# A change to a kernel

A Trainium2 kernel in Tile for eight cores. Each change is traced through the code before it is run; then its result is given, and at the end why.

## The inputs

From the reference program:

~~~python
kernel_name = 'mk_seq_preln_d2_jaxref_r4_616591'
~~~

The reference program's inputs, by name, type and shape, before any split over the cores:

~~~text
L0_attn_x: bfloat16 [4, 512, 1024]
L0_ffn_W_base: bfloat16 [1024, 1024]
L0_ffn_b_base: bfloat16 [1024]
L0_ffn_W_gate: bfloat16 [8, 1024]
L0_ffn_A: bfloat16 [8, 16, 1024]
L0_ffn_B: bfloat16 [8, 1024, 16]
L1_attn_wq_a: bfloat16 [256, 1024]
L1_attn_q_a_ln_w: bfloat16 [256]
L1_attn_wq_b: bfloat16 [4096, 256]
L1_attn_wkv_a: bfloat16 [128, 1024]
L1_attn_kv_a_ln_w: bfloat16 [64]
L1_attn_wkv_b: bfloat16 [6144, 64]
L1_attn_wo: bfloat16 [1024, 4096]
L1_ffn_W: bfloat16 [1024, 1024]
L1_ffn_b: bfloat16 [1024]
L1_ffn_A: bfloat16 [8, 16, 1024]
L1_ffn_B: bfloat16 [8, 1024, 16]
L1_ffn_router_W: bfloat16 [8, 1024]
L1_ffn_router_b: bfloat16 [8]
~~~

## The kernel

This version passes the check below. Parts that the changes do not touch are left out, as marked.

~~~python
import contextlib
import math
import ml_dtypes
import numpy as np
import concourse.bass as bass
from concourse import mybir
BF = mybir.dt.bfloat16
FH = mybir.dt.float16
F32 = mybir.dt.float32
I32 = mybir.dt.int32
ACT = mybir.ActivationFunctionType
ALU = mybir.AluOpType
AX = mybir.AxisListType
C4 = 11
GROUP = [list(range(8))]
SM_SCALE = 128 ** -0.5 * (0.1 * math.log(128.0) + 1.0) ** 2
W8 = ("core_a", "core_b", "hbm")
def input_shard_spec():
    return {
        "L0_ffn_W_base": (W8, None),
        "L0_ffn_W_gate": (None, W8),
        "L0_ffn_A": (None, None, W8),
# ... lines 23 to 33 left out
def _rope_tables():
    dim, base, factor = 64, 10000.0, 128.0
    def corr(r):
        return dim * math.log(2048 / (r * 2 * math.pi)) / (2 * math.log(base))
    low = max(math.floor(corr(32.0)), 0)
    high = min(math.ceil(corr(1.0)), dim - 1)
    hi = high + 0.001 if low == high else float(high)
    ramp = np.clip((np.arange(dim // 2, dtype=np.float32) - low) / (hi - low), 0.0, 1.0)
    keep = 1.0 - ramp
    extra = 1.0 / base ** (np.arange(0, dim, 2, dtype=np.float32) / dim)
    inv = extra / factor * (1.0 - keep) + extra * keep
    fr = np.outer(np.arange(512, dtype=np.float32), inv)
    emb = np.concatenate([fr, fr], -1)
    return np.cos(emb).astype(np.float32), np.sin(emb).astype(np.float32)
def _tables():
# ... lines 49 to 64 left out
    cb = np.concatenate([np.eye(128), pm, selg.reshape(128, 640)], 1).astype(ml_dtypes.bfloat16)
    m64 = np.zeros((128, 4, 16), np.float32)
    par = np.zeros((128, 128), np.float32)
    for i in range(128):
        h, q = i // 16, i % 16
        m64[i, h // 2, q] = 1.0
        par[i, (h % 2) * 64:(h % 2) * 64 + 64] = 1.0
    ch = np.concatenate([np.eye(128), m64.reshape(128, 64), par], 1).astype(np.float16)
    selr = np.zeros((128, 16), np.float32)
    selr[p, p % 16] = 1.0
    pair = np.zeros((128, 128), np.float32)
    pair[p, p % 64] = 0.5
    pair[p, p % 64 + 64] = 0.5
    noti = np.tile(1.0 - np.eye(4).reshape(1, 16), (128, 1))
    i2 = np.zeros((128, 2), np.float32)
    i2[:2] = np.eye(2)
    cf = np.concatenate([selr, pair, noti, i2], 1).astype(np.float32)
    cos, sin = _rope_tables()
    pf = np.zeros((8, 128, 386), np.float32)
    mk = np.zeros((8, 128, 128), np.float32)
    q = p % 16
    for r in range(8):
        pos = np.tile(8 * np.arange(64) + r, 2)
# ... lines 88 to 101 left out
def kernel(tc, ins, outs):
# ... lines 103 to 106 left out
    cb_d, ch_d, cf_d = nc.inline_tensor(cb_np, "tab_cb"), nc.inline_tensor(ch_np, "tab_ch"), nc.inline_tensor(cf_np, "tab_cf")
    pf_d, mk_d = nc.inline_tensor(pf_np, "tab_pf"), nc.inline_tensor(mk_np, "tab_mk")
    V, S, G, T = nc.vector, nc.scalar, nc.gpsimd, nc.tensor
    def bc(ap, shape):
        return ap.to_broadcast(shape)
    with tc.sbuf_pool(name="keep", bufs=1) as kp, tc.psum_pool(name="ps", bufs=2) as ps, \
            tc.sbuf_pool(name="wk", bufs=2) as wk:
        def ps_s():
            return ps.tile([128, 512], F32, name="s", tag="s", bufs=3)
        def ps_a(shape, dt):
            return ps.tile(shape, dt, name="a", tag="a")
        def ps_o(shape, dt=F32):
            return ps.tile(shape, dt, name="o", tag="o", bufs=1)
        def ps_f(shape, dt=F32):
            return ps.tile(shape, dt, name="f", tag="f", bufs=2)
        def c4(dt, cols, name):
            return wk.tile([128, cols], dt, name=name, tag="c4", bufs=C4)
        gr = kp.tile([128, 1024], F32, name="gr")
        w0 = kp.tile([128, 8, 1288], BF, name="w0")
        qa = kp.tile([128, 8, 448], BF, name="qa")
        wq = kp.tile([128, 8, 2, 768], FH, name="wq")
        wov = kp.tile([128, 8, 2, 1024], FH, name="wov")
        w1 = kp.tile([128, 8, 1288], BF, name="w1")
        kall = kp.tile([128, 2, 8, 128], FH, name="kall")
        rall = kp.tile([2, 2, 8, 8], F32, name="rall")
        e16 = kp.tile([128, 8192], BF, name="e16")
        won = e16[:, 0:4096].rearrange("p (b v) -> p b v", b=8)
        woT = e16[:, 4096:8192].rearrange("p (h d) -> p h d", h=4)
        yall = [e16[:].rearrange("p (r d) -> p r d", r=8),
                wq[:].rearrange("p r a f -> p (r a f)")[:, 0:8192].bitcast(BF).rearrange("p (r d) -> p r d", r=8)]
        kp2 = gr[:].bitcast(FH).rearrange("p (t a k) -> p t a k", t=2, a=8)
        oT = w0[:].rearrange("p r f -> p (r f)")[:, 0:4096].bitcast(FH).rearrange("p (t h k) -> p t h k", t=2, h=16)
        cb = kp.tile([128, 960], BF, name="cb")
        ch = kp.tile([128, 320], FH, name="ch")
        cf = kp.tile([128, 162], F32, name="cf")
        pf = kp.tile([128, 386], F32, name="pf")
        mk = kp.tile([128, 128], BF, name="mk")
        x = kp.tile([128, 2, 1024], F32, name="x")
        idb, pmx, selg = cb[:, 0:128], cb[:, 128:320], cb[:, 320:960].rearrange("p (k c) -> p k c", k=10)
        idh, m64, par = ch[:, 0:128], ch[:, 128:192], ch[:, 192:320]
        selr, pairm, noti, id2 = cf[:, 0:16], cf[:, 16:144], cf[:, 144:160], cf[0:2, 160:162]
        cosq, sinq, cosk, sink, mwt = pf[:, 0:128], pf[:, 128:256], pf[:, 256:320], pf[:, 320:384], pf[:, 384:386]
        def rsqrt(dst, src, eps, k):
            q_ = wk.tile([128, 4, 4], F32, name="rsq", bufs=6)
            v, y, a, z = (q_[:, j, 0:k] for j in range(4))
            V.tensor_scalar(v, src, eps, 256.0, op0=ALU.add, op1=ALU.mult)
            V.tensor_scalar(y.bitcast(I32), v.bitcast(I32), -0.5, 1597463007.0, op0=ALU.mult, op1=ALU.add)
            for src_, dst_, cst in ((y, z, 3.0), (z, dst, 12.0)):
                if k == 1:
                    V.scalar_tensor_tensor(a, v, src_, src_, op0=ALU.mult, op1=ALU.mult)
                else:
                    V.tensor_tensor(a, v, src_, op=ALU.mult)
                    V.tensor_tensor(a, a, src_, op=ALU.mult)
                V.scalar_tensor_tensor(dst_, a, cst, src_, op0=ALU.subtract, op1=ALU.mult)
        with tc.collective(replica_groups=GROUP, sems=13,
                           shared_outs=[t[:] for t in (gr, w0, qa, wq, wov, w1, kall, rall, e16)]) as cc:
            sems = list(cc.sems)
            def bcast(k, dst, src, pat):
                inc = cc.remote_dma_broadcast_einops(dst, src, remote_sem=sems[k], repeat=pat)
                cc.wait_inc(sems[k], inc, acquire=[dst])
            xA = c4(BF, 2048, "xA")[:].rearrange("p (n l) -> p n l", n=4)
            xB = c4(BF, 2048, "xB")[:].rearrange("p (t l) -> p t l", t=2)
            xv = ins["L0_attn_x"].rearrange("b (c r) l -> r c b l", r=8)[bass.ds(pid, 1)].rearrange("o c b l -> (o c) b l")
            for lh in range(2):
                nc.sync.dma_start(out=xA[lh * 64:(lh + 1) * 64], in_=xv[:, :, lh * 512:(lh + 1) * 512])
            nc.scalar.dma_start(out=cf[:], in_=cf_d[:, :])
            nc.scalar.dma_start(out=ch[:], in_=ch_d[:, :])
            nc.scalar.dma_start(out=cb[:], in_=cb_d[:, :])
            n0 = c4(BF, 1664, "n0")
            n1 = c4(BF, 1536, "n1")
            n2_ = c4(BF, 2048, "n2")
            W0n, A0n, B0n, qan, kan = n0[:, 0:1024], n0[:, 1024:1152], n0[:, 1152:1280], n0[:, 1280:1536], n0[:, 1536:1664]
            W1n, A1n, B1n, gn = n1[:, 0:1024], n1[:, 1024:1152], n1[:, 1152:1280], n1[0:8, 1280:1536]
# ... lines 180 to 197 left out
            qw16 = kp.tile([128, 2], BF, name="qw16")
            nc.sync.dma_start(out=qw16[:], in_=ins["L1_attn_q_a_ln_w"].rearrange("(b p) -> p b", p=128))
            nc.sync.dma_start(out=won, in_=ins["L1_attn_wo"].rearrange("(b p) v -> p b v", p=128))
            bia = kp.tile([1, 2, 1024], BF, name="bia")
# ... lines 202 to 205 left out
            kw16 = kp.tile([128, 64], BF, name="kw16")
            nc.sync.dma_start(out=kw16[:], in_=ins["L1_attn_kv_a_ln_w"][:].unsqueeze(0).to_broadcast([128, 64]))
            rb16 = kp.tile([2, 8], BF, name="rb16")
            nc.sync.dma_start(out=rb16[:], in_=ins["L1_ffn_router_b"][:].unsqueeze(0).to_broadcast([2, 8]))
            nc.sync.dma_start(out=W1n, in_=ins["L1_ffn_W"][:, :])
            nc.sync.dma_start(out=A1n, in_=ins["L1_ffn_A"].rearrange("e r d -> (e r) d"))
            nc.sync.dma_start(out=B1n.rearrange("p (e r) -> p e r", e=8), in_=ins["L1_ffn_B"].rearrange("e o r -> o e r"))
            ones = kp.tile([1, 128], BF, name="ones")
            G.memset(ones[:], 1.0)
            lhz = wk.tile([128, 512], BF, name="lhz", tag="pp", bufs=4)
            V.memset(lhz[:], 0.0)
            pz = ps_f([128, 512])
            for _ in range(20):
                T.matmul(pz[:], lhz[:, 0:128], lhz[:], start=True, stop=True, skip_group_check=True)
            warm = kp.tile([1, 1], F32, name="warm")
            G.memset(warm[:], 0.0)
            S.activation(warm[:], warm[:], ACT.Exp)
            early = contextlib.ExitStack()
            early.enter_context(tc.manual_schedule(engines={mybir.EngineType.PE, mybir.EngineType.Pool}))
            st = wk.tile([128, 4, 6], F32, name="st", bufs=1)
            mv = wk.tile([128, 4, 2], F32, name="mv", bufs=1)
            for n in range(4):
                V.bn_stats(st[:, n], xA[:, n])
                V.bn_aggr(mv[:, n], st[:, n])
            me = wk.tile([128, 4, 2], F32, name="me", bufs=1)
            V.tensor_copy(me[:, :, 0], mv[:, :, 0])
            V.tensor_tensor(me[:, :, 1], mv[:, :, 0], mv[:, :, 0], op=ALU.mult)
            V.tensor_tensor(me[:, :, 1], me[:, :, 1], mv[:, :, 1], op=ALU.add)
            pst = ps_o([128, 8])
            T.matmul(pst[:], pairm, me[:].rearrange("p n k -> p (n k)"), start=True, stop=True)
            mr = wk.tile([128, 4, 2], F32, name="mr", bufs=1)
            V.tensor_copy(mr[:], pst[:].rearrange("p (n k) -> p n k", k=2))
            m2 = wk.tile([128, 4], F32, name="m2", bufs=1)
            V.tensor_tensor(m2[:], mr[:, :, 0], mr[:, :, 0], op=ALU.mult)
            V.tensor_tensor(m2[:], mr[:, :, 1], m2[:], op=ALU.subtract)
            rsqrt(mr[:, :, 1], m2[:], 1e-5, 4)
            hA = c4(FH, 2048, "hA")[:].rearrange("p (n l) -> p n l", n=4)
            psg = ps_o([64, 512])
            k = 0
            for n in range(3, -1, -1):
                w = 4 - n
                V.tensor_scalar(hA[:, n], xA[:, n], mr[:, n, 0:1], mr[:, n, 1:2], op0=ALU.subtract, op1=ALU.mult)
                prod = c4(FH, 2048, "prod")[:].rearrange("p (j l) -> p j l", j=4)
                V.tensor_tensor(prod[:, 0:w], bc(hA[:, n:n + 1], [128, w, 512]), hA[:, n:4], op=ALU.mult)
                base = sum(4 - j for j in range(n))
                for j in range(w):
                    T.matmul(psg[:], selg[:, base + j], prod[:, j], start=(k == 0), stop=(k == 9))
                    k += 1
            gs = c4(F32, 1024, "gs")
            S.copy(gs[0:16, 0:512], psg[0:16])
            V.tensor_copy(gs[0:16, 512:1024], psg[32:48])
            bcast(0, gr[:], gs[0:16, :], "R p f -> S (R p) f")
            hT = c4(FH, 2048, "hT")[:].rearrange("p (a j n c) -> p a j n c", a=2, j=4, n=4)
            for j in range(4):
                pt = ps_a([128, 4, 2, 64], FH)
                for n in range(4):
                    T.transpose(pt[:, n].rearrange("p a c -> p (a c)"), hA[:, n, j * 128:(j + 1) * 128], idh)
                S.copy(hT[:, :, j].rearrange("p a n c -> p n a c"), pt[:])
            s1 = c4(BF, 1288, "s1")
# ... lines 265 to 270 left out
            T.transpose(pt[:, 128:256], A0n, idb)
            T.transpose(pt[:, 256:264], gn[:, 0], idb[0:8, 0:8])
            T.transpose(pt[:, 264:272], gn[:, 1], idb[0:8, 0:8])
            V.tensor_copy(s1[:, 1024:1288], pt[:, 0:264])
            bcast(1, w0[:], s1[:, 0:1288], "R p f -> S p R f")
            s5 = c4(BF, 1288, "s5")
            V.tensor_copy(s5[:, 1280:1288], pt[:, 264:272])
            s2 = wk.tile([128, 448], BF, name="s2", tag="pp", bufs=4)
            pt = ps_a([128, 1024], BF)
            for b in range(2):
                T.transpose(pt[:, b * 128:(b + 1) * 128], qan[:, b], idb)
            S.copy(s2[:, 0:256], pt[:, 0:256])
            pk = ps_a([128, 192], F32)
            T.matmul(pk[:], kan, pmx, start=True, stop=True)
            V.tensor_copy(s2[:, 256:448], pk[:])
            bcast(2, qa[:], s2[:], "R p f -> S p R f")
            qw = kp.tile([128, 2], F32, name="qw")
# ... lines 288 to 291 left out
            for lb in range(2):
                pq, pr_ = ps_s(), ps_f([128, 256])
                for h in range(4):
                    lw = qbn[:, h, lb * 128:(lb + 1) * 128]
                    T.matmul(pq[:, h * 128:(h + 1) * 128], lw, qrhs[:, h, 0:128], start=True, stop=True)
                    T.matmul(pr_[:, h * 64:64 + h * 64], lw, qrhs[:, h, 128:192], start=True, stop=True)
                S.activation(s3[:, lb, 0:512], pq[:], ACT.Copy, scale=qw[:, lb:lb + 1])
                V.tensor_scalar(s3[:, lb, 512:768], pr_[:], qw[:, lb:lb + 1], None, op0=ALU.mult)
            bcast(3, wq[:], s3, "R p a f -> S p R a f")
            s4_ = []
            def prep_wov(pr):
                if pr == 0:
                    s4_.append(c4(FH, 2048, "s4")[:].rearrange("p (a f) -> p a f", a=2))
                s4 = s4_[0]
                for hh in range(2):
                    h = pr * 2 + hh
                    pt = ps_a([128, 1024], BF)
                    for b in range(8):
                        T.transpose(pt[:, b * 128:(b + 1) * 128], won[:, b, h * 128:(h + 1) * 128], idb)
                    (V.tensor_copy if h % 2 else S.copy)(woT[:, h], pt[:])
                for half in range(2):
                    po = ps_f([128, 512])
                    for hh in range(2):
                        T.matmul(po[hh * 64:(hh + 1) * 64, :], wvn[:, pr * 2 + hh],
                                 woT[:, pr * 2 + hh, half * 512:(half + 1) * 512], start=True, stop=True)
                    S.copy(s4[:, pr, half * 512:(half + 1) * 512], po[:])
            def prep_w1():
                pt = ps_a([128, 1024], BF)
                for b in range(8):
                    T.transpose(pt[:, b * 128:(b + 1) * 128], W1n[:, b * 128:(b + 1) * 128], idb)
                S.copy(s5[:, 0:1024], pt[:])
                pt = ps_a([128, 1024], BF)
                T.transpose(pt[:, 0:128], B1n, idb)
                T.transpose(pt[:, 128:256], A1n, idb)
                V.tensor_copy(s5[:, 1024:1280], pt[:, 0:256])
# ... lines 327 to 330 left out
            mx = wk.tile([128, 8, 4], F32, name="mx", bufs=1)
            V.tensor_reduce(mx[:], gv, axis=AX.X, op=ALU.max)
            e = wk.tile([128, 2, 8, 16], F32, name="e", bufs=1)
            em = lambda k: e[:, k].rearrange("p b (m n) -> p b m n", m=4)
            en = lambda k: e[:, k].rearrange("p b (m n) -> p b n m", m=4)
            V.tensor_tensor(em(0), pg[:].rearrange("p b (m n) -> p b m n", m=4), bc(mx[:].unsqueeze(2), [128, 8, 4, 4]), op=ALU.subtract)
            S.activation(e[:, 0], e[:, 0], ACT.Exp, scale=1.0 / math.sqrt(512.0))
            se = wk.tile([128, 8, 4], F32, name="se", bufs=1)
            V.tensor_reduce(se[:], en(0), axis=AX.X, op=ALU.add)
            V.reciprocal(se[:], se[:])
            V.tensor_tensor(em(1), em(0), bc(se[:].unsqueeze(2), [128, 8, 4, 4]), op=ALU.mult)
            V.tensor_scalar(e[:, 1, :, 0:16:5], e[:, 1, :, 0:16:5], 1.0, None, op0=ALU.add)
            P2 = wk.tile([128, 8, 16, 2], FH, name="P2", bufs=1)
            for d in range(2):
                V.tensor_copy(P2[:, :, :, d], e[:, 1])
            hTv = hT.rearrange("p a j n c -> p (a j) n c")
            st0 = [wk.tile([128, 2, 6], F32, name="lnst", bufs=4) for _ in range(2)]
            for b2 in range(2):
                pm_ = [ps_s(), ps_s()]
                for t in range(2):
                    T.matmul(pm_[t][:], idb, xB[:, t, b2 * 512:(b2 + 1) * 512], start=True, stop=False, skip_group_check=True)
                for bb in range(4):
                    b = b2 * 4 + bb
                    tmp = wk.tile([128, 1024], FH, name="tmp", tag="pp", bufs=4)
                    (G if b in (2, 5) else V).tensor_tensor(tmp[:].rearrange("p (m n c d) -> p (m n) c d", m=4, n=4, d=2).rearrange("p (m n) c d -> p m n (c d)", m=4).rearrange("p m n (c d) -> p m n c d", d=2),
                                    bc(P2[:, b].rearrange("p (m n) d -> p m n d", m=4).unsqueeze(3), [128, 4, 4, 32, 2]),
                                    bc(hTv[:, b].unsqueeze(2), [128, 4, 4, 64]).rearrange("p m n (c d) -> p m n c d", d=2), op=ALU.mult)
                    tv = tmp[:].rearrange("p (m t k) -> p m t k", m=4, t=2)
                    for t in range(2):
                        for m in range(4):
                            T.matmul(pm_[t][:, bb * 128:(bb + 1) * 128], tv[:, m, t], idh, start=False, stop=(m == 3), skip_group_check=True)
                for t in range(2):
                    V.bn_stats(st0[t][:, b2], pm_[t][:])
                    S.copy(x[:, t, b2 * 512:(b2 + 1) * 512], pm_[t][:])
            def layer_norm_T(t, s_=None, fill=None):
                lt = c4(FH, 2048, "lnh")
                h_, hT_ = lt[:, 0:1024], lt[:, 1024:2048].rearrange("p (b k) -> p b k", b=8)
                if s_ is None:
                    s_ = wk.tile([128, 2, 6], F32, name="lnst", bufs=4)
                    for k_ in range(2):
                        V.bn_stats(s_[:, k_], x[:, t, k_ * 512:(k_ + 1) * 512])
                mv_ = wk.tile([128, 4], F32, name="lnmv", bufs=4)
                V.bn_aggr(mv_[:, 0:2], s_[:])
                rsqrt(mv_[:, 2:3], mv_[:, 1:2], 1e-5, 1)
                V.scalar_tensor_tensor(mv_[:, 3:4], mv_[:, 0:1], -1.0, mv_[:, 2:3], op0=ALU.mult, op1=ALU.mult)
                S.activation(h_[:, 512:1024], x[:, t, 512:1024], ACT.Identity, scale=mv_[:, 2:3], bias=mv_[:, 3:4])
                V.tensor_scalar(h_[:, 0:512], x[:, t, 0:512], mv_[:, 0:1], mv_[:, 2:3], op0=ALU.subtract, op1=ALU.mult)
                if fill is not None:
                    fill()
                pt_ = ps_a([128, 8, 128], FH)
                for b_ in range(8):
                    T.transpose(pt_[:, b_], h_[:, b_ * 128:(b_ + 1) * 128], idh)
                V.tensor_copy(hT_[:, 0:4], pt_[:, 0:4])
                S.copy(hT_[:, 4:8], pt_[:, 4:8])
                return hT_
            def ffn0(t, h1):
                pl = ps_a([128, 136], F32)
                for b in range(8):
                    T.matmul(pl[:], h1[:, b], w0[:, b, 1152:1288], start=(b == 0), stop=(b == 7))
                lg = wk.tile([128, 4, 8], F32, name="lg", bufs=4)
                lg0, m8, ge, rw = (lg[:, j] for j in range(4))
                V.tensor_copy(lg0, pl[:, 128:136])
                V.max(m8, lg0)
                V.tensor_scalar(ge, lg0, m8[:, 1:2], None, op0=ALU.is_ge)
                V.tensor_scalar(lg0, lg0, m8[:, 0:1], None, op0=ALU.subtract)
                S.activation(lg0, lg0, ACT.Exp)
                V.tensor_tensor(rw, lg0, ge, op=ALU.mult)
                sm = wk.tile([128, 1], F32, name="sm", bufs=4)
                V.tensor_reduce(sm[:], rw, axis=AX.X, op=ALU.add)
                V.reciprocal(sm[:], sm[:])
                V.tensor_scalar(rw, rw, sm[:], None, op0=ALU.mult)
                tw = wk.tile([128, 2, 128], FH, name="tw")
                V.tensor_tensor(tw[:, 0].rearrange("p (e r) -> p e r", e=8), pl[:, 0:128].rearrange("p (e r) -> p e r", e=8),
                                bc(rw.unsqueeze(2), [128, 8, 16]), op=ALU.mult)
                pf_ = [ps_s(), ps_s()]
                for half in range(2):
                    o_ = pf_[half][:]
                    for b in range(8):
                        T.matmul(o_, h1[:, b], w0[:, half * 4:half * 4 + 4, b * 128:(b + 1) * 128], start=(b == 0), stop=False)
                    T.matmul(o_, ones[:], bia[:, 0, half * 512:(half + 1) * 512], start=False, stop=False)
                pt = ps_a([128, 128], FH)
                T.transpose(pt[:], tw[:, 0], idh)
                S.copy(tw[:, 1], pt[:])
                for half in range(2):
                    T.matmul(pf_[half][:], tw[:, 1], w0[:, half * 4:half * 4 + 4, 1024:1152], start=False, stop=True)
                for half in range(2):
                    hs = slice(half * 512, (half + 1) * 512)
                    V.tensor_tensor(x[:, t, hs], pf_[half][:], x[:, t, hs], op=ALU.add)
            def latents(t, h2):
                pl = ps_f([128, 448])
                for b in range(8):
                    T.matmul(pl[:], h2[:, b], qa[:, b], start=(b == 0), stop=(b == 7))
                ss = wk.tile([128, 4], F32, name="ss")
                sj = wk.tile([128, 256], FH, name="sj", bufs=1)
                S.activation(sj[:, 0:64], pl[:, 256:320], ACT.Square, scale=1.0 / 8, accum_out=ss[:, 0:1])
                S.activation(sj[:], pl[:, 0:256], ACT.Square, scale=1.0 / 16, accum_out=ss[:, 1:2])
                k1 = wk.tile([128, 2, 64], F32, name="k1", bufs=1)
                V.tensor_tensor(k1[:, 0], pl[:, 320:384], cosk, op=ALU.mult)
                V.tensor_tensor(k1[:, 1], pl[:, 384:448], sink, op=ALU.mult)
                nat = wk.tile([128, 384], FH, name="nat", bufs=1)
                V.tensor_tensor(nat[:, 64:128], k1[:, 0], k1[:, 1], op=ALU.add)
                rsqrt(ss[:, 2:4], ss[:, 0:2], 1e-6, 2)
                V.scalar_tensor_tensor(nat[:, 0:64], pl[:, 256:320], ss[:, 2:3], kw16[:], op0=ALU.mult, op1=ALU.mult)
                S.activation(nat[:, 128:384], pl[:, 0:256], ACT.Copy, scale=ss[:, 3:4])
                lat = wk.tile([128, 3, 128], FH, name="lat")
                pt = ps_a([128, 3, 128], FH)
                for j in range(3):
                    T.transpose(pt[:, j], nat[:, j * 128:(j + 1) * 128], idh)
                V.tensor_copy(lat[:, 0], pt[:, 0])
                bcast(6 + t, kall[:, t], lat[:, 0], "R p f -> S p R f")
                S.copy(lat[:, 1:3], pt[:, 1:3])
                return lat[:, 1:3]
            def queries(t, hg, ql):
                qt = c4(FH, 2048, "qt")
                q = qt[:, 0:1024].rearrange("p (a h q) -> p h a q", a=8, h=8)
# ... lines 446 to 449 left out
                def main_pe(rr):
                    pq = hold[rr] = ps_f([128, 512])
                    for h in range(4):
                        for lb in range(2):
                            T.matmul(pq[:, h * 128:(h + 1) * 128], wq[:, hg * 2 + rr, lb, h * 128:(h + 1) * 128], ql[:, lb], start=(lb == 0), stop=(lb == 1))
                def main_v(rr):
                    V.tensor_tensor(q[:, rr * 4:rr * 4 + 4], v(hold[rr][:], 4), b4(cosq, 4), op=ALU.mult)
                def rot_pe():
                    pq = hold[2] = ps_f([128, 512])
                    for k in range(4):
                        for lb in range(2):
                            T.matmul(pq[:, k * 128:(k + 1) * 128], wq[:, hg * 2 + k // 2, lb, 512 + k % 2 * 128:640 + k % 2 * 128], ql[:, lb], start=(lb == 0), stop=(lb == 1))
                def rot_v():
                    V.tensor_tensor(v(t2, 4), v(hold[2][:], 4), b4(sinq, 4), op=ALU.mult)
                def add(rr):
                    for k in range(2):
                        dst = q[64:128, rr * 4 + k:rr * 4 + 4:2]
                        (G if k else V).tensor_tensor(dst, dst, v(t2[k * 64:(k + 1) * 64, rr * 256:(rr + 1) * 256], 2), op=ALU.add)
                chunks = [[lambda: rot_pe()],
                          [lambda: main_pe(0), lambda: rot_v()],
                          [lambda: main_pe(1), lambda: main_v(0), lambda: add(0)],
                          [lambda: main_v(1), lambda: add(1)]]
                return qt[:, 0:1024].rearrange("p (a k) -> p a k", a=8), chunks
            def values(t):
                ve = c4(FH, 1536, "veo")[:].rearrange("p (a f) -> p a f", a=8)
                G.memset(ve[:, :, 0:64], 0.0)
                G.memset(ve[:, :, 128:192], 0.0)
                V.tensor_copy(kp2[:, t].rearrange("p a (r c) -> p a r c", r=8), kall[:, t].rearrange("p r (a c) -> p a r c", a=8))
                pv_ = ps_a([128, 8, 64], FH)
                for a in range(8):
                    T.transpose(pv_[:, a], kp2[0:64, t, a], idh[0:64, 0:64])
                V.tensor_copy(ve[:, :, 64:128], pv_[:])
                return ve
            class Unit:
                pass
            blocks = [(t, hg) for t in range(2) for hg in range(4)]
            units = []
            for t, hg in blocks:
                for i in range(4):
                    for n in range(2):
                        u = Unit()
                        u.t, u.hg, u.i, u.n, u.w, u.k = t, hg, i, n, 128 * (i + 1), len(units)
                        units.append(u)
            Q, VE, PO, RS = {}, {}, {}, {}
            def st_S(u):
                u.s = ps_s()
                T.matmul(u.s[:, 0:u.w], Q[u.t, u.hg][:, u.n * 4 + u.i], kp2[:, u.t, u.n * 4:u.n * 4 + u.i + 1].rearrange("p a k -> p (a k)"),
                         start=True, stop=False, skip_group_check=True)
                T.matmul(u.s[:, u.w - 128:u.w], idb, mk[:], start=False, stop=True, skip_group_check=True)
            def st_M(u):
                u.mn = wk.tile([128, 1], F32, name="mn", bufs=4)
                V.tensor_reduce(u.mn[:], u.s[:, 0:u.w], axis=AX.X, op=ALU.min)
            def st_E(u):
                if u.i == 0 and u.n == 0:
                    RS[u.t, u.hg] = wk.tile([128, 2, 4], F32, name="rs", bufs=3)
                u.pp = wk.tile([128, 2, 512], FH, name="pp", tag="pp", bufs=4)
                S.activation(u.pp[:, 0, 0:u.w], u.s[:, 0:u.w], ACT.Exp, scale=-1.0, bias=u.mn[:], accum_out=RS[u.t, u.hg][:, u.n, u.i:u.i + 1])
            def st_X(u):
                u.pt = ps_a([128, 4, 128], FH)
                for j in range(u.i + 1):
                    T.transpose(u.pt[:, j], u.pp[:, 0, j * 128:(j + 1) * 128], idh)
            def st_C(u):
                (V.tensor_copy if u.k % 4 == 3 else S.copy)(u.pp[:, 1, 0:u.w], u.pt[:, 0:u.i + 1].rearrange("p j k -> p (j k)"))
            def st_O(u):
                if u.i == 0 and u.n == 0:
                    PO[u.t, u.hg] = ps_o([128, 2, 4, 4, 16])
                po = PO[u.t, u.hg]
                pe = u.pp[:, 1].rearrange("p (j h e q) -> p j e h q", j=4, e=2, q=16)
                for j in range(u.i + 1):
                    T.matmul(po[:, u.n, u.i], VE[u.t][:, u.n * 4 + j, 64:192], pe[:, j, 0], start=(j == 0), stop=False, skip_group_check=True)
                    T.matmul(po[:, u.n, u.i], VE[u.t][:, u.n * 4 + j, 0:128], pe[:, j, 1], start=False, stop=(j == u.i), skip_group_check=True)
            def finish(t, hg):
                rs, hold = RS[t, hg], {}
                def a():
                    nb = hold["nb"] = c4(FH, 2048, "nb")
                    V.reciprocal(rs[:], rs[:])
                    G.tensor_tensor(nb[:, 0:512].rearrange("p (a k) -> p a k", a=8), bc(m64.unsqueeze(1), [128, 8, 64]),
                                    bc(rs[:].rearrange("p n i -> p (n i)").unsqueeze(2), [128, 8, 64]), op=ALU.mult)
                    S.copy(nb[:, 1024:2048].bitcast(F32), PO[t, hg][:].rearrange("p n i h q -> p (n i h q)"))
                def b():
                    pn = hold["pn"] = ps_a([128, 512], F32)
                    T.matmul(pn[:], par, hold["nb"][:, 0:512], start=True, stop=True)
                def c():
                    V.tensor_tensor(oT[:, t, hg * 4:hg * 4 + 4].rearrange("p h (a q) -> p a h q", a=8),
                                    hold["nb"][:, 1024:2048].bitcast(F32).rearrange("p (a h q) -> p a h q", a=8, h=4),
                                    hold["pn"][:].rearrange("p (a h q) -> p a h q", a=8, h=4), op=ALU.mult)
                return a, b, c
            def project(t, p0, p1):
                for half in range(2):
                    hs = slice(half * 512, (half + 1) * 512)
                    pw = ps_f([128, 512])
                    for g in range(p0, p1, 4):
                        for pr in range(g, g + 4):
                            T.matmul(pw[:], oT[:, t, pr], wov[:, pr // 2, pr % 2, hs], start=(pr == p0), stop=(pr == p1 - 1))
                        yield
                    V.tensor_tensor(x[:, t, hs], pw[:], x[:, t, hs], op=ALU.add)
                    yield
            def ffn1(t):
                lt = c4(FH, 2048, "lnh")
                h_, h3 = lt[:, 0:1024], lt[:, 1024:2048].rearrange("p (b k) -> p b k", b=8)
                s_ = wk.tile([128, 2, 6], F32, name="lnst", bufs=4)
                for k_ in range(2):
                    V.bn_stats(s_[:, k_], x[:, t, k_ * 512:(k_ + 1) * 512])
                mv_ = wk.tile([128, 4], F32, name="lnmv", bufs=4)
# ... lines 554 to 572 left out
                lg3 = wk.tile([128, 8], F32, name="lg3")
# ... lines 574 to 576 left out
                rsd = wk.tile([2, 8], F32, name="rsd")
# ... lines 578 to 583 left out
                tS = wk.tile([128, 128], F32, name="tS", bufs=1)
# ... lines 585 to 595 left out
                rl = wk.tile([2, 10], F32, name="rl")
# ... lines 597 to 603 left out
                rx = wk.tile([2, 8, 16], F32, name="rx")
# ... lines 605 to 608 left out
                rwt = wk.tile([128, 2], F32, name="rwt")
                V.tensor_copy(rwt[:], prw[:])
                tT = wk.tile([128, 2, 64], FH, name="tT")
# ... lines 612 to 620 left out
            def store(t, y):
# ... lines 622 to 625 left out
                else:
                    for half in range(2):
                        hs = slice(half * 512, (half + 1) * 512)
                        bcast(11 + half, yall[1][:, :, hs], y[:, hs], "R p f -> S p R f")
                    for half in range(2):
                        hs = slice(half * 512, (half + 1) * 512)
                        for n in range(2):
                            nc.sync.dma_start(out=ov[1, n, :, :, hs], in_=yall[1][n * 64:(n + 1) * 64, :, hs])
            h10 = layer_norm_T(0, st0[0], lambda: prep_wov(0))
            h11 = layer_norm_T(1, st0[1])
            ffn0(0, h10)
            ffn0(1, h11)
            ql = [latents(0, layer_norm_T(0, fill=lambda: prep_wov(1)))]
            ql.append(latents(1, layer_norm_T(1, fill=prep_w1)))
            early.close()
            bcast(4, wov[:], s4_[0], "R p a f -> S p R a f")
            bcast(5, w1[:], s5[:, 0:1288], "R p f -> S p R f")
            ET = mybir.EngineType
            with tc.manual_schedule(engines={ET.Pool}):
# ... lines 645 to 650 left out
                for b, (t, hg) in enumerate(blocks[1:]):
                    nxt, ch_ = None, None
                    def start(t=t, hg=hg, b=b):
                        Q[t, hg], ch2 = queries(t, hg, ql[t])
                        for j, c_ in enumerate(ch2):
                            work[b * 8 + 2 + j] += c_
                    work[b * 8 + 1].append(start)
                work[20].append(lambda: VE.__setitem__(1, values(1)))
                def chain():
                    yield from project(0, 0, 16)
                    yield from ffn1(0)
# ... lines 662 to 689 left out
~~~

## The check

Each version is built for the chip and then run in the instruction-level simulator with its race detector on. The run must end, and the outputs must be finite and agree with the reference within bounds. A version can fail by a data race, a semaphore race, a deadlock, NaN or inf, wrong values, a read of memory that it has not written, or a refusal by the build. The simulator fills memory that was never written with NaN and refuses most reads of bytes that still belong to an earlier tile. Tile gives a tile its slot at its first write; tiles of one tag take their slots in the order in which the code first writes them, while other ready work may be reordered; a deadlock over slots is found when the kernel is built. The race detector takes semaphore waits and drains, with what follows from them, as order. Queue order serves between TensorE's matmuls and transposes, except in the row-tile case below; on another engine it does not order a compute instruction's write after an earlier compute instruction's read, whatever the distance. It also counts as data races, when nothing orders them, two engines on one PSUM bank and 32-partition quadrant, reads included; two matmuls from different row tiles of one tiling mode into one bank and quadrant; and two Pool instructions in which different Q7 cores both read or both write the same 16 partitions, the cores being counted from each operand's start partition. A wait on an engine's compute instruction covers its earlier compute instructions. Most reads of SBUF or PSUM bytes last written under another tensor's name are refused, padding included.

## Change 1, to the kernel above

~~~diff
--- before.py
+++ after.py
@@ -69,16 +69,15 @@
         h, q = i // 16, i % 16
         m64[i, h // 2, q] = 1.0
         par[i, (h % 2) * 64:(h % 2) * 64 + 64] = 1.0
-    ch = np.concatenate([np.eye(128), m64.reshape(128, 64), par], 1).astype(np.float16)
     selr = np.zeros((128, 16), np.float32)
     selr[p, p % 16] = 1.0
+    ch = np.concatenate([np.eye(128), m64.reshape(128, 64), par, selr], 1).astype(np.float16)
     pair = np.zeros((128, 128), np.float32)
     pair[p, p % 64] = 0.5
     pair[p, p % 64 + 64] = 0.5
-    noti = np.tile(1.0 - np.eye(4).reshape(1, 16), (128, 1))
     i2 = np.zeros((128, 2), np.float32)
     i2[:2] = np.eye(2)
-    cf = np.concatenate([selr, pair, noti, i2], 1).astype(np.float32)
+    cf = np.concatenate([pair, i2], 1).astype(np.float32)
     cos, sin = _rope_tables()
     pf = np.zeros((8, 128, 386), np.float32)
     mk = np.zeros((8, 128, 128), np.float32)
@@ -121,7 +120,7 @@
             return ps.tile(shape, dt, name="f", tag="f", bufs=2)
         def c4(dt, cols, name):
             return wk.tile([128, cols], dt, name=name, tag="c4", bufs=C4)
-        gr = kp.tile([128, 1024], F32, name="gr")
+        gr = kp.tile([128, 1024], FH, name="gr")
         w0 = kp.tile([128, 8, 1288], BF, name="w0")
         qa = kp.tile([128, 8, 448], BF, name="qa")
         wq = kp.tile([128, 8, 2, 768], FH, name="wq")
@@ -134,17 +133,17 @@
         woT = e16[:, 4096:8192].rearrange("p (h d) -> p h d", h=4)
         yall = [e16[:].rearrange("p (r d) -> p r d", r=8),
                 wq[:].rearrange("p r a f -> p (r a f)")[:, 0:8192].bitcast(BF).rearrange("p (r d) -> p r d", r=8)]
-        kp2 = gr[:].bitcast(FH).rearrange("p (t a k) -> p t a k", t=2, a=8)
+        kp2 = [gr[:].rearrange("p (a k) -> p a k", a=8), w0[:].rearrange("p r f -> p (r f)")[:, 4096:5120].bitcast(FH).rearrange("p (a k) -> p a k", a=8)]
         oT = w0[:].rearrange("p r f -> p (r f)")[:, 0:4096].bitcast(FH).rearrange("p (t h k) -> p t h k", t=2, h=16)
         cb = kp.tile([128, 960], BF, name="cb")
-        ch = kp.tile([128, 320], FH, name="ch")
-        cf = kp.tile([128, 162], F32, name="cf")
+        ch = kp.tile([128, 336], FH, name="ch")
+        cf = kp.tile([128, 130], F32, name="cf")
         pf = kp.tile([128, 386], F32, name="pf")
         mk = kp.tile([128, 128], BF, name="mk")
         x = kp.tile([128, 2, 1024], F32, name="x")
         idb, pmx, selg = cb[:, 0:128], cb[:, 128:320], cb[:, 320:960].rearrange("p (k c) -> p k c", k=10)
         idh, m64, par = ch[:, 0:128], ch[:, 128:192], ch[:, 192:320]
-        selr, pairm, noti, id2 = cf[:, 0:16], cf[:, 16:144], cf[:, 144:160], cf[0:2, 160:162]
+        selr, pairm, id2 = ch[:, 320:336], cf[:, 0:128], cf[0:2, 128:130]
         cosq, sinq, cosk, sink, mwt = pf[:, 0:128], pf[:, 128:256], pf[:, 256:320], pf[:, 320:384], pf[:, 384:386]
         def rsqrt(dst, src, eps, k):
             q_ = wk.tile([128, 4, 4], F32, name="rsq", bufs=6)
@@ -170,8 +169,8 @@
             for lh in range(2):
                 nc.sync.dma_start(out=xA[lh * 64:(lh + 1) * 64], in_=xv[:, :, lh * 512:(lh + 1) * 512])
             nc.scalar.dma_start(out=cf[:], in_=cf_d[:, :])
-            nc.scalar.dma_start(out=ch[:], in_=ch_d[:, :])
-            nc.scalar.dma_start(out=cb[:], in_=cb_d[:, :])
+            nc.sync.dma_start(out=cb[:], in_=cb_d[:, :])
+            nc.sync.dma_start(out=ch[:], in_=ch_d[:, :])
             n0 = c4(BF, 1664, "n0")
             n1 = c4(BF, 1536, "n1")
             n2_ = c4(BF, 2048, "n2")
@@ -212,11 +211,13 @@
             nc.sync.dma_start(out=B1n.rearrange("p (e r) -> p e r", e=8), in_=ins["L1_ffn_B"].rearrange("e o r -> o e r"))
             ones = kp.tile([1, 128], BF, name="ones")
             G.memset(ones[:], 1.0)
-            lhz = wk.tile([128, 512], BF, name="lhz", tag="pp", bufs=4)
-            V.memset(lhz[:], 0.0)
-            pz = ps_f([128, 512])
-            for _ in range(20):
-                T.matmul(pz[:], lhz[:, 0:128], lhz[:], start=True, stop=True, skip_group_check=True)
+            lhz = kall[:].rearrange("p t r k -> p (t r k)")[:, 0:512]
+            V.memset(lhz, 0.0)
+            def keep_warm(n, src):
+                pz = ps_f([128, 512])
+                for _ in range(n):
+                    T.matmul(pz[:], src[:, 0:128], src, start=True, stop=True, skip_group_check=True)
+            keep_warm(22, lhz)
             warm = kp.tile([1, 1], F32, name="warm")
             G.memset(warm[:], 0.0)
             S.activation(warm[:], warm[:], ACT.Exp)
@@ -224,13 +225,16 @@
             early.enter_context(tc.manual_schedule(engines={mybir.EngineType.PE, mybir.EngineType.Pool}))
             st = wk.tile([128, 4, 6], F32, name="st", bufs=1)
             mv = wk.tile([128, 4, 2], F32, name="mv", bufs=1)
-            for n in range(4):
+            me = wk.tile([128, 4, 2], F32, name="me", bufs=1)
+            jk = wk.tile([128, 512], FH, name="jk", tag="pp", bufs=4)
+            S.activation(jk[:], xA[:, 3], ACT.Identity, scale=1.0 / 512, accum_out=me[:, 3, 0:1])
+            S.activation(jk[:], xA[:, 3], ACT.Square, scale=512.0 ** -0.5, accum_out=me[:, 3, 1:2])
+            for n in range(3):
                 V.bn_stats(st[:, n], xA[:, n])
                 V.bn_aggr(mv[:, n], st[:, n])
-            me = wk.tile([128, 4, 2], F32, name="me", bufs=1)
-            V.tensor_copy(me[:, :, 0], mv[:, :, 0])
-            V.tensor_tensor(me[:, :, 1], mv[:, :, 0], mv[:, :, 0], op=ALU.mult)
-            V.tensor_tensor(me[:, :, 1], me[:, :, 1], mv[:, :, 1], op=ALU.add)
+            V.tensor_copy(me[:, 0:3, 0], mv[:, 0:3, 0])
+            V.tensor_tensor(me[:, 0:3, 1], mv[:, 0:3, 0], mv[:, 0:3, 0], op=ALU.mult)
+            V.tensor_tensor(me[:, 0:3, 1], me[:, 0:3, 1], mv[:, 0:3, 1], op=ALU.add)
             pst = ps_o([128, 8])
             T.matmul(pst[:], pairm, me[:].rearrange("p n k -> p (n k)"), start=True, stop=True)
             mr = wk.tile([128, 4, 2], F32, name="mr", bufs=1)
@@ -239,21 +243,25 @@
             V.tensor_tensor(m2[:], mr[:, :, 0], mr[:, :, 0], op=ALU.mult)
             V.tensor_tensor(m2[:], mr[:, :, 1], m2[:], op=ALU.subtract)
             rsqrt(mr[:, :, 1], m2[:], 1e-5, 4)
+            V.scalar_tensor_tensor(m2[:], mr[:, :, 0], -1.0, mr[:, :, 1], op0=ALU.mult, op1=ALU.mult)
             hA = c4(FH, 2048, "hA")[:].rearrange("p (n l) -> p n l", n=4)
             psg = ps_o([64, 512])
             k = 0
             for n in range(3, -1, -1):
                 w = 4 - n
-                V.tensor_scalar(hA[:, n], xA[:, n], mr[:, n, 0:1], mr[:, n, 1:2], op0=ALU.subtract, op1=ALU.mult)
+                if n < 2:
+                    S.activation(hA[:, n], xA[:, n], ACT.Identity, scale=mr[:, n, 1:2], bias=m2[:, n:n + 1])
+                else:
+                    V.tensor_scalar(hA[:, n], xA[:, n], mr[:, n, 0:1], mr[:, n, 1:2], op0=ALU.subtract, op1=ALU.mult)
                 prod = c4(FH, 2048, "prod")[:].rearrange("p (j l) -> p j l", j=4)
                 V.tensor_tensor(prod[:, 0:w], bc(hA[:, n:n + 1], [128, w, 512]), hA[:, n:4], op=ALU.mult)
                 base = sum(4 - j for j in range(n))
                 for j in range(w):
                     T.matmul(psg[:], selg[:, base + j], prod[:, j], start=(k == 0), stop=(k == 9))
                     k += 1
-            gs = c4(F32, 1024, "gs")
-            S.copy(gs[0:16, 0:512], psg[0:16])
-            V.tensor_copy(gs[0:16, 512:1024], psg[32:48])
+            gs = wk.tile([128, 1024], FH, name="gs", tag="pp", bufs=4)
+            S.activation(gs[0:16, 0:512], psg[0:16], ACT.Copy, scale=512.0 ** -0.5)
+            V.tensor_scalar(gs[0:16, 512:1024], psg[32:48], 512.0 ** -0.5, None, op0=ALU.mult)
             bcast(0, gr[:], gs[0:16, :], "R p f -> S (R p) f")
             hT = c4(FH, 2048, "hT")[:].rearrange("p (a j n c) -> p a j n c", a=2, j=4, n=4)
             for j in range(4):
@@ -275,7 +283,7 @@
             bcast(1, w0[:], s1[:, 0:1288], "R p f -> S p R f")
             s5 = c4(BF, 1288, "s5")
             V.tensor_copy(s5[:, 1280:1288], pt[:, 264:272])
-            s2 = wk.tile([128, 448], BF, name="s2", tag="pp", bufs=4)
+            s2 = c4(BF, 448, "s2")
             pt = ps_a([128, 1024], BF)
             for b in range(2):
                 T.transpose(pt[:, b * 128:(b + 1) * 128], qan[:, b], idb)
@@ -299,22 +307,20 @@
                 V.tensor_scalar(s3[:, lb, 512:768], pr_[:], qw[:, lb:lb + 1], None, op0=ALU.mult)
             bcast(3, wq[:], s3, "R p a f -> S p R a f")
             s4_ = []
-            def prep_wov(pr):
+            def prep_wov_t(h):
+                pt = ps_a([128, 1024], BF)
+                for b in range(8):
+                    T.transpose(pt[:, b * 128:(b + 1) * 128], won[:, b, h * 128:(h + 1) * 128], idb)
+                S.copy(woT[:, h], pt[:])
+            def prep_wov_m(pr):
                 if pr == 0:
                     s4_.append(c4(FH, 2048, "s4")[:].rearrange("p (a f) -> p a f", a=2))
-                s4 = s4_[0]
-                for hh in range(2):
-                    h = pr * 2 + hh
-                    pt = ps_a([128, 1024], BF)
-                    for b in range(8):
-                        T.transpose(pt[:, b * 128:(b + 1) * 128], won[:, b, h * 128:(h + 1) * 128], idb)
-                    (V.tensor_copy if h % 2 else S.copy)(woT[:, h], pt[:])
                 for half in range(2):
                     po = ps_f([128, 512])
                     for hh in range(2):
                         T.matmul(po[hh * 64:(hh + 1) * 64, :], wvn[:, pr * 2 + hh],
                                  woT[:, pr * 2 + hh, half * 512:(half + 1) * 512], start=True, stop=True)
-                    S.copy(s4[:, pr, half * 512:(half + 1) * 512], po[:])
+                    S.copy(s4_[0][:, pr, half * 512:(half + 1) * 512], po[:])
             def prep_w1():
                 pt = ps_a([128, 1024], BF)
                 for b in range(8):
@@ -334,7 +340,7 @@
             em = lambda k: e[:, k].rearrange("p b (m n) -> p b m n", m=4)
             en = lambda k: e[:, k].rearrange("p b (m n) -> p b n m", m=4)
             V.tensor_tensor(em(0), pg[:].rearrange("p b (m n) -> p b m n", m=4), bc(mx[:].unsqueeze(2), [128, 8, 4, 4]), op=ALU.subtract)
-            S.activation(e[:, 0], e[:, 0], ACT.Exp, scale=1.0 / math.sqrt(512.0))
+            S.activation(e[:, 0], e[:, 0], ACT.Exp, )
             se = wk.tile([128, 8, 4], F32, name="se", bufs=1)
             V.tensor_reduce(se[:], en(0), axis=AX.X, op=ALU.add)
             V.reciprocal(se[:], se[:])
@@ -343,6 +349,8 @@
             P2 = wk.tile([128, 8, 16, 2], FH, name="P2", bufs=1)
             for d in range(2):
                 V.tensor_copy(P2[:, :, :, d], e[:, 1])
+            prep_wov_t(0)
+            prep_wov_t(1)
             hTv = hT.rearrange("p a j n c -> p (a j) n c")
             st0 = [wk.tile([128, 2, 6], F32, name="lnst", bufs=4) for _ in range(2)]
             for b2 in range(2):
@@ -352,7 +360,7 @@
                 for bb in range(4):
                     b = b2 * 4 + bb
                     tmp = wk.tile([128, 1024], FH, name="tmp", tag="pp", bufs=4)
-                    (G if b in (2, 5) else V).tensor_tensor(tmp[:].rearrange("p (m n c d) -> p (m n) c d", m=4, n=4, d=2).rearrange("p (m n) c d -> p m n (c d)", m=4).rearrange("p m n (c d) -> p m n c d", d=2),
+                    (G if b in (2, 6) else V).tensor_tensor(tmp[:].rearrange("p (m n c d) -> p (m n) c d", m=4, n=4, d=2).rearrange("p (m n) c d -> p m n (c d)", m=4).rearrange("p m n (c d) -> p m n c d", d=2),
                                     bc(P2[:, b].rearrange("p (m n) d -> p m n d", m=4).unsqueeze(3), [128, 4, 4, 32, 2]),
                                     bc(hTv[:, b].unsqueeze(2), [128, 4, 4, 64]).rearrange("p m n (c d) -> p m n c d", d=2), op=ALU.mult)
                     tv = tmp[:].rearrange("p (m t k) -> p m t k", m=4, t=2)
@@ -362,9 +370,9 @@
                 for t in range(2):
                     V.bn_stats(st0[t][:, b2], pm_[t][:])
                     S.copy(x[:, t, b2 * 512:(b2 + 1) * 512], pm_[t][:])
-            def layer_norm_T(t, s_=None, fill=None):
+            def layer_norm_a(t, s_=None):
                 lt = c4(FH, 2048, "lnh")
-                h_, hT_ = lt[:, 0:1024], lt[:, 1024:2048].rearrange("p (b k) -> p b k", b=8)
+                h_ = lt[:, 0:1024]
                 if s_ is None:
                     s_ = wk.tile([128, 2, 6], F32, name="lnst", bufs=4)
                     for k_ in range(2):
@@ -375,15 +383,17 @@
                 V.scalar_tensor_tensor(mv_[:, 3:4], mv_[:, 0:1], -1.0, mv_[:, 2:3], op0=ALU.mult, op1=ALU.mult)
                 S.activation(h_[:, 512:1024], x[:, t, 512:1024], ACT.Identity, scale=mv_[:, 2:3], bias=mv_[:, 3:4])
                 V.tensor_scalar(h_[:, 0:512], x[:, t, 0:512], mv_[:, 0:1], mv_[:, 2:3], op0=ALU.subtract, op1=ALU.mult)
-                if fill is not None:
-                    fill()
+                return lt
+            def layer_norm_b(lt):
+                h_, hT_ = lt[:, 0:1024], lt[:, 1024:2048].rearrange("p (b k) -> p b k", b=8)
                 pt_ = ps_a([128, 8, 128], FH)
                 for b_ in range(8):
                     T.transpose(pt_[:, b_], h_[:, b_ * 128:(b_ + 1) * 128], idh)
                 V.tensor_copy(hT_[:, 0:4], pt_[:, 0:4])
                 S.copy(hT_[:, 4:8], pt_[:, 4:8])
                 return hT_
-            def ffn0(t, h1):
+            st_ = {}
+            def ffn0_gate(t, h1):
                 pl = ps_a([128, 136], F32)
                 for b in range(8):
                     T.matmul(pl[:], h1[:, b], w0[:, b, 1152:1288], start=(b == 0), stop=(b == 7))
@@ -402,12 +412,17 @@
                 tw = wk.tile([128, 2, 128], FH, name="tw")
                 V.tensor_tensor(tw[:, 0].rearrange("p (e r) -> p e r", e=8), pl[:, 0:128].rearrange("p (e r) -> p e r", e=8),
                                 bc(rw.unsqueeze(2), [128, 8, 16]), op=ALU.mult)
-                pf_ = [ps_s(), ps_s()]
+                st_[t] = [tw]
+            def ffn0_main(t, h1):
+                pf_ = [ps_s(), ps_s()] if t == 0 else [ps_s(), ps_f([128, 512])]
                 for half in range(2):
                     o_ = pf_[half][:]
+                    T.matmul(o_, ones[:], bia[:, 0, half * 512:(half + 1) * 512], start=True, stop=False)
                     for b in range(8):
-                        T.matmul(o_, h1[:, b], w0[:, half * 4:half * 4 + 4, b * 128:(b + 1) * 128], start=(b == 0), stop=False)
-                    T.matmul(o_, ones[:], bia[:, 0, half * 512:(half + 1) * 512], start=False, stop=False)
+                        T.matmul(o_, h1[:, b], w0[:, half * 4:half * 4 + 4, b * 128:(b + 1) * 128], start=False, stop=False)
+                st_[t].append(pf_)
+            def ffn0_lora(t):
+                tw, pf_ = st_[t]
                 pt = ps_a([128, 128], FH)
                 T.transpose(pt[:], tw[:, 0], idh)
                 S.copy(tw[:, 1], pt[:])
@@ -416,7 +431,7 @@
                 for half in range(2):
                     hs = slice(half * 512, (half + 1) * 512)
                     V.tensor_tensor(x[:, t, hs], pf_[half][:], x[:, t, hs], op=ALU.add)
-            def latents(t, h2):
+            def lat_a(t, h2):
                 pl = ps_f([128, 448])
                 for b in range(8):
                     T.matmul(pl[:], h2[:, b], qa[:, b], start=(b == 0), stop=(b == 7))
@@ -432,6 +447,9 @@
                 rsqrt(ss[:, 2:4], ss[:, 0:2], 1e-6, 2)
                 V.scalar_tensor_tensor(nat[:, 0:64], pl[:, 256:320], ss[:, 2:3], kw16[:], op0=ALU.mult, op1=ALU.mult)
                 S.activation(nat[:, 128:384], pl[:, 0:256], ACT.Copy, scale=ss[:, 3:4])
+                st_[2 + t] = nat
+            def lat_b(t):
+                nat = st_[2 + t]
                 lat = wk.tile([128, 3, 128], FH, name="lat")
                 pt = ps_a([128, 3, 128], FH)
                 for j in range(3):
@@ -474,10 +492,10 @@
                 ve = c4(FH, 1536, "veo")[:].rearrange("p (a f) -> p a f", a=8)
                 G.memset(ve[:, :, 0:64], 0.0)
                 G.memset(ve[:, :, 128:192], 0.0)
-                V.tensor_copy(kp2[:, t].rearrange("p a (r c) -> p a r c", r=8), kall[:, t].rearrange("p r (a c) -> p a r c", a=8))
+                V.tensor_copy(kp2[t].rearrange("p a (r c) -> p a r c", r=8), kall[:, t].rearrange("p r (a c) -> p a r c", a=8))
                 pv_ = ps_a([128, 8, 64], FH)
                 for a in range(8):
-                    T.transpose(pv_[:, a], kp2[0:64, t, a], idh[0:64, 0:64])
+                    T.transpose(pv_[:, a], kp2[t][0:64, a], idh[0:64, 0:64])
                 V.tensor_copy(ve[:, :, 64:128], pv_[:])
                 return ve
             class Unit:
@@ -493,7 +511,7 @@
             Q, VE, PO, RS = {}, {}, {}, {}
             def st_S(u):
                 u.s = ps_s()
-                T.matmul(u.s[:, 0:u.w], Q[u.t, u.hg][:, u.n * 4 + u.i], kp2[:, u.t, u.n * 4:u.n * 4 + u.i + 1].rearrange("p a k -> p (a k)"),
+                T.matmul(u.s[:, 0:u.w], Q[u.t, u.hg][:, u.n * 4 + u.i], kp2[u.t][:, u.n * 4:u.n * 4 + u.i + 1].rearrange("p a k -> p (a k)"),
                          start=True, stop=False, skip_group_check=True)
                 T.matmul(u.s[:, u.w - 128:u.w], idb, mk[:], start=False, stop=True, skip_group_check=True)
             def st_M(u):
@@ -631,12 +649,29 @@
                         hs = slice(half * 512, (half + 1) * 512)
                         for n in range(2):
                             nc.sync.dma_start(out=ov[1, n, :, :, hs], in_=yall[1][n * 64:(n + 1) * 64, :, hs])
-            h10 = layer_norm_T(0, st0[0], lambda: prep_wov(0))
-            h11 = layer_norm_T(1, st0[1])
-            ffn0(0, h10)
-            ffn0(1, h11)
-            ql = [latents(0, layer_norm_T(0, fill=lambda: prep_wov(1)))]
-            ql.append(latents(1, layer_norm_T(1, fill=prep_w1)))
+            keep_warm(8, cb[:, 320:832])
+            h1a = layer_norm_a(0, st0[0])
+            h1b = layer_norm_a(1, st0[1])
+            h10 = layer_norm_b(h1a)
+            ffn0_gate(0, h10)
+            ffn0_main(0, h10)
+            h11 = layer_norm_b(h1b)
+            ffn0_lora(0)
+            h2a = layer_norm_a(0)
+            ffn0_gate(1, h11)
+            ffn0_main(1, h11)
+            h20 = layer_norm_b(h2a)
+            ffn0_lora(1)
+            h2b = layer_norm_a(1)
+            lat_a(0, h20)
+            prep_wov_t(2)
+            prep_wov_t(3)
+            prep_wov_m(0)
+            ql = [lat_b(0)]
+            prep_wov_m(1)
+            lat_a(1, layer_norm_b(h2b))
+            prep_w1()
+            ql.append(lat_b(1))
             early.close()
             bcast(4, wov[:], s4_[0], "R p a f -> S p R a f")
             bcast(5, w1[:], s5[:, 0:1288], "R p f -> S p R f")
~~~

### Trace

1. The hunks in order.
 - Tables: `selr` moves from `cf` to `ch` (336 columns); `noti` goes; `cf` has 130.
 - `gr` becomes FH; `kp2` becomes a list, `gr` and a slice of `w0`.
 - The `cb`/`ch` loads move to the sync queue.
 - Warm-up reads `kall` instead of a "pp" tile.
 - Statistics of n=3 run on ScalarE through `jk` ("pp"); `hA` for n<2 is made on ScalarE with a bias from `m2`.
 - `gs` is FH in "pp", scaled; `s2` goes to "c4".
 - `prep_wov`, `layer_norm_T`, `ffn0` and `latents` are split; the Exp scale goes; Pool takes b=6 instead of 5.
 - `kp2[t]` indexing; then a new order of calls with a second `keep_warm`.

2. Table widths. `ch` is 128+64+128+16 = 336 and `selr = ch[:, 320:336]`. `cf` is 128+2 = 130, `pairm` 0:128, `id2` 128:130. `selr` is assigned before `ch` concatenates it. The readers of `selr` and any reader of `noti` lie in left-out lines. The printed `V.tensor_scalar(e[:, 1, :, 0:16:5], ...)` does not need `noti`, and `selr` and `gr` change to fp16 together, which suits the gate product whose result is `pg`.

3. Does the broadcast still fit? `gs[0:16, :]` is 16 x 1024 FH, and `(R p)` is 8x16 = 128 rows of `gr`, also FH. Its two halves are written from `psg[0:16]` by ScalarE and `psg[32:48]` by VectorE. These are quadrants 0 and 1, so the simultaneous reads do not collide by the Trainium skill's PSUM page. Both outputs are SBUF, where fp16 is legal. Both carry 512^-0.5, and the Exp loses exactly 1/sqrt(512). The max is taken after scaling, so the softmax is the same. Diagonal logits near 22 are split over eight ranks, about 3 each, with fp16 error around 1e-3. That stays far from a gross error.

4. Statistics for n=3. `scale=1.0/512` with Identity accumulates the half-row mean into `me[:, 3, 0:1]`; Square with 512^-0.5 accumulates x²/512 into `me[:, 3, 1:2]`. VectorE fills 0:3 of both columns with mean and mean²+variance, so all eight columns are written before `pairm` reads them. `pairm` halves and sums the two halves. The accumulators are F32; `jk` is only a discarded FH output. Correct.

5. The new bias. After `rsqrt(mr[:, :, 1], m2[:], ...)` has read `m2`, it is overwritten by mean·(−1)·rstd. Identity then gives x·rstd − mean·rstd, equal to the subtract-then-multiply form. The overwrite after the read is within one tile and Tile waits for it. Loop n=3,2 uses VectorE, n=1,0 ScalarE; `prod` reads `hA[:, n:4]`, all written by then.

6. Who else writes the bytes of `lhz`? It is the first 512 columns of flattened `kall`, inside t=0. `V.memset(lhz, 0.0)` writes them under the name `kall`, so the 22 matmuls read written zeros. Could a peer's `bcast(6, kall[:, 0], ...)` land while they still read? That peer needs `w0` and `qa`, which this core sends through `s1` and `s2`, made from PE transposes. The manual PE order begins after the warm-up, so this path alone is not a complete proof. However, `kall` is listed in `shared_outs`, and a collective has ready signals that its peers wait for. The same form is needed by `e16` and `wq`, used locally before remote `yall` data land there. With the access tracked under `kall`, the destination is ready only after the warm-up reads.

7. Overlap in `w0`. `oT` takes flat columns 0:4096 (2x16x128). `kp2[1]` takes 4096:5120, which is 8x128. A row has 8x1288 = 10304, so both fit and are disjoint. `values(1)` comes at `work[20]`, after both `ffn0_main` and `ffn0_lora` calls read `w0`; the write is under that tensor's name, so Tile orders it. `kp2[0]` fills 1024 columns of `gr` and is written after the gate product. The `tensor_copy` view has 8x8x16 elements on both sides.

8. "pp", four slots of 2048 bytes: `jk`, `gs`, `tmp0`, `tmp1`, then `tmp2` takes `jk`'s slot. `tmp3` takes `gs`'s after broadcast 0, which the gate already needs. `tmp4` to `tmp7` follow the matmuls of earlier ones in the same order. The Pool order is b=2 then b=6, matching code order. No cycle.

9. "c4", eleven slots. At the start: `xA`, `xB`, `n0`, `n1`, `n2`, `hA`, four `prod` = 10, `hT` = 11. `s1` takes a slot freed by `prod` or `xA`, `s5` and `s2` likewise; `gs` leaving offsets `s2` entering. Later, `n1`, `n2`, `s5` are held while `h1a`, `h1b`, `h2a`, `h2b`, `s4` appear in that order: at most eight besides sends that finish without later PE work. `s4` is first written after `h2b`, and nothing before needs it. Left-out lines may add users, but they are not changed.

10. PSUM slots under the fixed PE order. "s" has 3: the `pm_` pairs are evacuated by V and S; `ffn0_main(0)` takes two, `ffn0_main(1)` one plus an "f". `ffn0_lora(0)` precedes `ffn0_main(1)`, so its release needs no later matmul. "f" has 2: pf for t=1 is released after `ffn0_lora(1)`; `lat_a(0)` takes the other, then `po` takes a freed slot, and so on. The `pz` tiles are released after their matmuls.
"a" has 2: `layer_norm_b(h1a)`, gate 0, `layer_norm_b(h1b)`, lora 0, gate 1, `layer_norm_b(h2a)`, lora 1. Each holder is drained by V or S from inputs made earlier on PE. Gate 0's `pl` is drained when `tw` is written, which lora 0 reads anyway. No wait points forward.

11. Does the reordered accumulation stay right? The bias matmul now has `start=True` over all 512 columns and 128 partitions; eight matmuls and the LoRA one add. By the Trainium skill's PSUM page that first write clears and sets the whole bank. K=1 against K=128 is not two row tiles of one tiling mode, and PE order covers them. `keep_warm` writes its own bank, not one with an open group.

12. Data carried by the split. `st_[t]` is `[tw]`, then `pf_` is appended, then unpacked: gate, main, lora hold for t=0 and t=1. `st_[2+t]` holds `nat`, bufs=1: `lat_b(0)` transposes it before `lat_a(1)` writes the next. `tw` has two slots for two tiles; "lnst" has four for `st0` twice and two more before `ffn1`. `h2a` follows lora 0's add to `x[:, 0]`, and `h2b` follows lora 1's. `prep_wov_t(0..3)` each precede the `prep_wov_m` that reads them; `s4` is complete before `bcast(4, ...)`.

13. Weighing. No printed line yields a fault. The riskiest new access is the warm-up inside `kall`, closed by its place in `shared_outs` with the ready signals; what remains is the left-out users of `selr` and `noti`. The forecast is a pass.

Verdict before the run: it passes the check (chance of passing: 82 in 100).

### Result

The version passed the check.

## Why change 1 passed

A near version failed with a data race:

~~~text
concourse.bass_interp.WorkerRaceCondition: Worker process crashed during simulation: 1 (exit code 1), 2 (exit code 1), 3 (exit code 1), 4 (exit code 1), 5 (exit code 1), 6 (exit code 1), 7 (exit code 1), 8 (exit code 1)
Worker 1 raised bass_rust.RaceCondition: Multi-core race on kall_116: prior op issued by core 0, current op issued by core 3 (detected on core 0)
WRITE(kall_116) without proper synchronization with prior op READ(kall_116) which is core 0 PE instruction #359, but this WRITE is only synchronized with core 0 PE instructions through #127.
[cut]
~~~

From that version to this one:

~~~diff
--- before.py
+++ after.py
@@ -214,9 +214,9 @@
             lhz = kall[:].rearrange("p t r k -> p (t r k)")[:, 0:512]
             V.memset(lhz, 0.0)
-            def keep_warm(n):
+            def keep_warm(n, src):
                 pz = ps_f([128, 512])
                 for _ in range(n):
-                    T.matmul(pz[:], lhz[:, 0:128], lhz, start=True, stop=True, skip_group_check=True)
-            keep_warm(22)
+                    T.matmul(pz[:], src[:, 0:128], src, start=True, stop=True, skip_group_check=True)
+            keep_warm(22, lhz)
             warm = kp.tile([1, 1], F32, name="warm")
             G.memset(warm[:], 0.0)
@@ -650,5 +650,5 @@
                         for n in range(2):
                             nc.sync.dma_start(out=ov[1, n, :, :, hs], in_=yall[1][n * 64:(n + 1) * 64, :, hs])
-            keep_warm(8)
+            keep_warm(8, cb[:, 320:832])
             h1a = layer_norm_a(0, st0[0])
             h1b = layer_norm_a(1, st0[1])
~~~

The riskiest place is the warm-up, which reads `lhz`, a view of `kall`. Every core pushes into that buffer with `bcast(6 + t, kall[:, t], lat[:, 0], ...)`. A local matmul reading `kall` must therefore be ordered before any peer's write.

The late call `keep_warm(8, cb[:, 320:832])` keeps this right. `cb` is a private table, absent from `shared_outs` and loaded by its own DMA, and the 512 columns lie inside `selg`. On TensorE, only the early `keep_warm(22, lhz)` still reads `kall`; `values` reads it on VectorE, after the peers' data have arrived.

In the near version the late call was `keep_warm(8)`, reading `lhz` again. The message reports core 3's WRITE of `kall_116` against core 0's PE instruction #359, a READ, with order only through PE #127. #359 is one of those eight matmuls: the repair takes only their source off `kall`, leaves the 22 early reads, and passes. Core 3 can reach its send once `gr`, `w0` and `qa` have arrived, so it need not follow core 0's later work. Likely the early reads are covered because they precede #127; the message does not name what carries that order. The printed `cc.wait_inc(sems[k], inc, acquire=[dst])` orders later local accesses of `dst`, not earlier ones, so it cannot protect an earlier read.

The deciding rule, from the message: a peer's write needs synchronization with the prior local read.

On a chip. No chip run of this version is shown, and a pass in the simulator leaves that open.

The trace in hindsight. The forecast was right, but step 6, the deciding one, closed on a wrong reason. It says "With the access tracked under `kall`, the destination is ready only after the warm-up reads". The near version kept that tracking and the same `shared_outs`, and its message gives order only through PE #127, while a `kall` read was #359. Being listed there does not cover every local read. Step 13 repeats it: "closed by its place in `shared_outs` with the ready signals". Step 11 placed `keep_warm` only by bank; no step noted that its second source is `cb`, the real protection. Steps 2, 9 and 13 leaned on left-out lines for `selr`, `noti` and other "c4" users; the pass settles those for the simulator.

To carry over. When scratch reads borrow a buffer that peers push into, check each read, late ones above all, for an order before the peers' write; its listing in `shared_outs` did not cover the late read here.
